# A change to a kernel

A Trainium2 kernel in Tile. Each change is traced through the code before it is run; then its result is given, and at the end why.

## The inputs

From the reference program:

~~~python
kernel_name = 'mk_gnn_preln_d1_gnn_r8_08bc4e'
_drawn_inputs = setup_inputs
def setup_inputs(seed: int=0):
    np.random.seed(seed)
    _w = jnp.asarray
    def _rec_inputs():
        import jax
        import jax.numpy as jnp
        _gk = jax.random.key(seed)
        x = -0.0003713 + 1 * jax.random.normal(jax.random.fold_in(_gk, 1), (12500, 128), jnp.float32)
        _s = jax.random.randint(jax.random.fold_in(_gk, 2), (200000,), 0, 12500, jnp.int32)
        _d = jax.random.randint(jax.random.fold_in(_gk, 3), (200000,), 0, 12500, jnp.int32)
        _loop = jnp.arange(12500, dtype=jnp.int32)
        src = jnp.concatenate([_s, _d, _loop])
        dst = jnp.concatenate([_d, _s, _loop])
        _o = jnp.argsort(dst, stable=True)
        src = src[_o]
        dst = dst[_o]
        edge_attr_48 = -4.21973e-05 + 0.999841 * jax.random.normal(jax.random.fold_in(_gk, 12), (412500, 48), jnp.float32)
        return (x, src, dst, edge_attr_48)
    x, src, dst, edge_attr_48 = _rec_inputs()
    def _L0_gnn_setup():
        import jax, jax.numpy as jnp
        import numpy as np
        N_NODES = 12500
        N_EDGES = 200000
        NODE_DIM = 128
        EDGE_DIM = 48
        GLOBAL_DIM = 64
        N_GRAPHS = 64
        HIDDEN = 256
        key = jax.random.key(seed)
        ks = jax.random.split(key, 9)
        nodes = jax.random.normal(ks[0], (N_NODES, NODE_DIM), dtype=jnp.float32)
        edges = jax.random.normal(ks[1], (N_EDGES, EDGE_DIM), dtype=jnp.float32)
        edge_index = jax.random.randint(ks[2], (2, N_EDGES), 0, N_NODES, dtype=jnp.int64)
        batch = jnp.sort(jax.random.randint(ks[3], (N_NODES,), 0, N_GRAPHS, dtype=jnp.int64))
        graph_globals = jax.random.normal(ks[4], (N_GRAPHS, GLOBAL_DIM), dtype=jnp.float32)
        in_dim = NODE_DIM + EDGE_DIM + GLOBAL_DIM
        s1 = 1.0 / np.sqrt(in_dim)
        s2 = 1.0 / np.sqrt(HIDDEN)
        W1 = jax.random.uniform(ks[5], (in_dim, HIDDEN), minval=-s1, maxval=s1, dtype=jnp.float32)
        b1 = jax.random.uniform(ks[6], (HIDDEN,), minval=-s1, maxval=s1, dtype=jnp.float32)
        W2 = jax.random.uniform(ks[7], (HIDDEN, NODE_DIM), minval=-s2, maxval=s2, dtype=jnp.float32)
        b2 = jax.random.uniform(ks[8], (NODE_DIM,), minval=-s2, maxval=s2, dtype=jnp.float32)
        return {'nodes': nodes, 'edges': edges, 'edge_index': edge_index, 'batch': batch, 'graph_globals': graph_globals, 'W1': W1, 'b1': b1, 'W2': W2, 'b2': b2}
    _L0_gnn_all = _L0_gnn_setup()
    _L0_gnn_in = {k: v for k, v in _L0_gnn_all.items() if k in ('graph_globals', 'W1', 'b1', 'W2', 'b2')}
    del _L0_gnn_all
    return {'x': x, 'src': src, 'dst': dst, 'edge_attr_48': edge_attr_48, 'L0_gnn_graph_globals': _L0_gnn_in['graph_globals'], 'L0_gnn_W1': _L0_gnn_in['W1'], 'L0_gnn_b1': _L0_gnn_in['b1'], 'L0_gnn_W2': _L0_gnn_in['W2'], 'L0_gnn_b2': _L0_gnn_in['b2']}
def setup_inputs(seed=0):
    import zlib
    import numpy as np
    out = dict(_drawn_inputs(seed))
    spreads = {}
    factors = {'L0_gnn_b1': 4.149}
    for name, (base, spread) in spreads.items():
        noise = np.random.default_rng([zlib.crc32(name.encode()), seed]).standard_normal(out[name].shape)
        drawn = base * np.exp(spread * noise) if base else spread * noise
        out[name] = jnp.asarray(drawn.astype(out[name].dtype))
    for name, factor in factors.items():
        out[name] = (out[name] * factor).astype(out[name].dtype)
    return out
~~~

## The kernel

This version passes the check below. Parts that the changes do not touch are left out, as marked.

~~~python
from contextlib import ExitStack
import concourse.bass as bass
import concourse.tile as tile
from concourse import mybir
from concourse.bass import ds
from concourse._compat import with_exitstack
F32 = mybir.dt.float32
I32 = mybir.dt.int32
AF = mybir.ActivationFunctionType
OP = mybir.AluOpType
AX = mybir.AxisListType
DVE = mybir.EngineType.DVE
PSUM = bass.MemoryType.PSUM
P = 128
EPS = 1e-5
@with_exitstack
def kernel_body(
    ctx: ExitStack,
    tc: tile.TileContext,
    x: bass.AP,
    dst: bass.AP,
    edge_attr: bass.AP,
    graph_globals: bass.AP,
    W1: bass.AP,
    b1: bass.AP,
    W2: bass.AP,
    b2: bass.AP,
    out: bass.AP,
):
    nc = tc.nc
    N, D = x.shape
    E, DE = edge_attr.shape
    G = graph_globals.shape[1]
    H = W1.shape[1]
    NH = H // P
    HI = 64
# ... lines 37 to 65 stand in the diff
        assert N % (4 * P) % 2 == 0 and N % (4 * P) <= 2 * P
        blocks.append((0, N % (4 * P) // 2, 2))
        n0 = N % (4 * P)
    while n0 < N:
        r = 4 if N - n0 > 4 * P else 2
# ... lines 71 to 94 stand in the diff
    w2 = const.tile([P, NH, D], F32)
    b1_sb = const.tile([P, NH], F32)
# ... lines 97 to 107 stand in the diff
        k = m - m % 16
# ... lines 109 to 211 stand in the diff
            xv = xt.rearrange("p r d -> p (r d)")[:, :r * D]
            for p0, p1 in by_rows(m):
                nc.sync.dma_start(xv[p0:p1], rows_of(x, a + p0 * r, p1 - p0, r))
            xs[j] = xt
        def stats(j):
            a, m, r = blocks[j]
            st = mp.tile([P, 4, 6], F32, name="st")
            mv = mp.tile([P, 4, 2], F32, name="mv")
            for q in range(r):
                nc.vector.bn_stats(st[:m, q, :], xs[j][:m, q, :])
            for q in range(r):
                nc.vector.bn_aggr(mv[:m, q, :], st[:m, q, :])
            scale[j] = st, mv
        def root(j):
            a, m, r = blocks[j]
            st, mv = scale[j]
            sc = mp.tile([P, 4], F32, name="sc4")
            nc.scalar.activation(sc[:m, :r], mv[:m, :r, 1], AF.Sqrt, bias=eps[:m])
            scale[j] = sc, mv
        def factors(j):
            a, m, r = blocks[j]
            sc, mv = scale[j]
            sh = mp.tile([P, 4], F32, name="sh4")
            nc.vector.reciprocal(sc[:m, :r], sc[:m, :r])
            nc.vector.scalar_tensor_tensor(sh[:m, :r], mv[:m, :r, 0], -1.0, sc[:m, :r], OP.mult, OP.mult)
            scale[j], shift[j] = sc, sh
        def plus_b2(j):
            a, m, r = blocks[j]
            xb = mp.tile([P, 4, D], F32, name="xb", bufs=4)
            nc.gpsimd.tensor_tensor(xb[:m, :r], xs[j][:m, :r], b2_sb[:m, None, :].to_broadcast([m, r, D]), OP.add)
            xbs[j] = xb
        def normal(j):
            a, m, r = blocks[j]
            xn = mp.tile([P, 4, D], F32, name="xn")
            for q in range(r):
                nc.scalar.activation(xn[:m, q], xs[j][:m, q], AF.Relu,
                                     bias=shift[j][:m, q:q + 1], scale=scale[j][:m, q:q + 1])
            ht[j] = xn
        def turn(j):
            a, m, r = blocks[j]
            pt = ps_t.tile([P, 512], F32, name="pt")
            for q in range(r):
                nc.tensor.transpose(pt[:, q * m:(q + 1) * m], ht[j][:m, q], ident[:m, :m])
            ht[j] = pt
        def keep(j):
            a, m, r = blocks[j]
            hT = mp.tile([P, 4 * P], F32, name="hT")
            nc.scalar.copy(hT[:, :m * r].rearrange("d (p r) -> d r p", r=r),
                           ht[j][:, :m * r].rearrange("d (r p) -> d r p", r=r))
            ht[j] = hT
        def bank(j, h):
            n = blocks[j][1] * blocks[j][2]
            small = n <= 256
            if h == 0 or not small:
                banks[j] = ps_h.tile([P, 512], F32, name="ph")
            return n, small, banks[j][:, 256 * h * small:256 * h * small + n]
        def first_h(j):
            for h in range(NH):
                n, small, ph = bank(j, h)
# ... lines 271 to 295 stand in the diff
            for h in range(NH):
                nc.scalar.activation(hids[j][:, h, :r, :m], hids.pop((j, h)).rearrange("h (p r) -> h r p", r=r),
# ... lines 298 to 317 stand in the diff
            nc.gpsimd.dma_start(w1a[HI:K2], W1[D:D + DE])
            nc.gpsimd.dma_start(w1u, W1[D + DE:D + DE + G])
            with nc.allow_non_contiguous_dma(reason="a few hundred numbers, once"):
                nc.gpsimd.dma_start(b1_sb, b1.rearrange("(a p) -> p a", p=P))
                nc.gpsimd.dma_start(u, graph_globals[0:1].rearrange("a g -> g a"))
# ... lines 323 to 473 stand in the diff
                           skip_runtime_bounds_check_because="clamped to 0..1 on the chip")
    with tc.If(isbad >= 1):
        WA = HI
        BA = 100
        assert N % BA == 0
        with tc.tile_pool(name="any", bufs=1) as ap, tc.tile_pool(
            name="ps_any", bufs=1, space=PSUM
        ) as pp:
            lo_row = ap.tile([1, NCH + 1], I32, name="lo_row")
            hi_row = ap.tile([1, NCH + 1], I32, name="hi_row")
            nc.gpsimd.memset(aggT, 0.0)
            def limits(df, rows, c0):
                sp = ap.tile([P, 2], F32, name="sp")
                nc.vector.tensor_reduce(sp[:rows, 0:1], df, AX.X, OP.min)
                nc.vector.tensor_reduce(sp[:rows, 1:2], df, AX.X, OP.max)
                nc.vector.tensor_scalar(sp[:rows], sp[:rows], 0.0, float(N - 1), OP.max, OP.min)
                for s, row in ((0, lo_row), (1, hi_row)):
                    pr = pp.tile([1, P], F32, name="pr")
                    nc.tensor.transpose(pr[:, :rows], sp[:rows, s:s + 1], ident[:rows, :rows])
                    nc.vector.tensor_copy(row[:, c0:c0 + rows], pr[:, :rows])
                return sp
            for c0 in range(0, NCH, P):
                rows = min(P, NCH - c0)
                di = ap.tile([P, CE], I32, name="di2")
                nc.sync.dma_start(di[:rows], dst[c0 * CE:(c0 + rows) * CE].rearrange("(c e) -> c e", e=CE))
                df = ap.tile([P, CE], F32, name="df2")
                nc.vector.tensor_copy(df[:rows], di[:rows])
                sp = limits(df[:rows], rows, c0)
                nc.vector.tensor_scalar(df[:rows], df[:rows], sp[:rows, 0:1], None, OP.subtract)
                dv = df.rearrange("c (p t) -> c t p", t=T)
                for t in range(T):
                    pt = pp.tile([P, P], F32, name="pt2")
                    nc.tensor.transpose(pt[:, :rows], dv[:rows, t, :], ident[:rows, :rows])
                    nc.scalar.copy(rel[:, c0:c0 + rows, t], pt[:, :rows])
            ta = NCH * CE
            d1 = ap.tile([1, TAIL], I32, name="d1")
            nc.sync.dma_start(d1, dst[None, ta:E])
            f1 = ap.tile([1, TAIL], F32, name="f1")
            nc.vector.tensor_copy(f1, d1)
            sp = limits(f1, 1, NCH)
            nc.vector.tensor_scalar(f1, f1, sp[0:1, 0:1], None, OP.subtract)
            for t in range(T):
                pt = pp.tile([P, P], F32, name="pt2")
                nc.tensor.transpose(pt[:TP, :1], f1.rearrange("c (p t) -> c t p", t=T)[:, t, :], ident[:1, :1])
                nc.scalar.copy(relt[:TP, t:t + 1], pt[:TP, :1])
            def windows(e, r_view, c, k):
                lo, hi = [nc.values_load(row[0:1, c], min_val=0, max_val=N - 1,
                                         skip_runtime_bounds_check_because="clamped to 0..N-1 on the chip")
                          for row in (lo_row, hi_row)]
                r = ap.tile([P, T], F32, name="r")
                nc.vector.tensor_scalar(r[:k], r_view, float(WA), None, OP.add)
                with tc.For_i(lo, hi + 1, WA) as at:
# ... lines 526 to 532 stand in the diff
                        nc.tensor.matmul(ps, e[:k, t * DE:(t + 1) * DE], oh[:k, t, :],
                                         start=(t == 0), stop=(t == T - 1))
                    to = aggT[:DE, ds(at + BEFORE, WA)]
                    nc.vector.tensor_tensor(to, to, ps, OP.add)
            with tc.For_i(0, NCH, 1) as c:
# ... lines 538 to 546 stand in the diff
                st = ap.tile([P, 6], F32, name="st2")
                mv = ap.tile([P, 2], F32, name="mv2")
                sc = ap.tile([P, 1], F32, name="sc2")
                sh = ap.tile([P, 1], F32, name="sh2")
                nc.vector.bn_stats(st[:BA], xt[:BA])
                nc.vector.bn_aggr(mv[:BA], st[:BA])
                nc.scalar.activation(sc[:BA], mv[:BA, 1:2], AF.Sqrt, bias=eps[:BA])
                nc.vector.reciprocal(sc[:BA], sc[:BA])
                nc.vector.scalar_tensor_tensor(sh[:BA], mv[:BA, 0:1], -1.0, sc[:BA], OP.mult, OP.mult)
                xn = ap.tile([P, D], F32, name="xn2")
                nc.scalar.activation(xn[:BA], xt[:BA], AF.Relu, bias=sh[:BA], scale=sc[:BA])
                pt = pp.tile([P, P], F32, name="pt2")
                nc.tensor.transpose(pt[:, :BA], xn[:BA], ident[:BA, :BA])
# ... lines 560 to 566 stand in the diff
                    nc.tensor.matmul(ph, w1h[:, h * P:(h + 1) * P], hT, start=True, stop=False)
                    nc.tensor.matmul(ph, w1a[:DE, h * P:(h + 1) * P], ag[:DE], start=False, stop=True)
                    nc.scalar.activation(hid[:, h], ph, AF.Relu, bias=bias[:, h:h + 1])
                po = pp.tile([P, D], F32, name="po2")
                for h in range(NH):
                    nc.tensor.matmul(po[:BA], hid[:, h], w2[:, h], start=(h == 0), stop=(h == NH - 1))
                ot = ap.tile([P, D], F32, name="ot2")
                nc.vector.tensor_tensor(ot[:BA], po[:BA], xt[:BA], OP.add)
                nc.vector.tensor_tensor(ot[:BA], ot[:BA], b2_sb[:BA], OP.add)
                nc.sync.dma_start(out[ds(a, BA)], ot[:BA])
_INS = ["x", "dst", "edge_attr_48", "L0_gnn_graph_globals", "L0_gnn_W1", "L0_gnn_b1", "L0_gnn_W2", "L0_gnn_b2"]
_OUTS = [((12500, 128), "float32")]
def kernel(**inputs):
    import numpy as _np
    import concourse.bacc as _bacc
    import concourse.tile as _tile
    from concourse import mybir as _mybir
    from concourse.bass_utils import run_bass_kernel_spmd as _run
    nc = _bacc.Bacc("TRN2", target_bir_lowering=False, num_devices=1)
    arrays, args = {}, []
    for name in _INS:
        a = _np.ascontiguousarray(inputs[name])
        arrays[f"in_{name}_dram"] = a
        args.append(nc.dram_tensor(f"in_{name}_dram", a.shape, _mybir.dt.from_np(a.dtype), kind="ExternalInput").ap())
    for i, (shape, dtype) in enumerate(_OUTS):
        dt = _mybir.dt.from_np(_np.dtype(dtype))
        args.append(nc.dram_tensor(f"out_{i}_dram", shape, dt, kind="ExternalOutput").ap())
# ... lines 594 to 598 left out
~~~

## The check

Each version is built for the chip and then run in the instruction-level simulator with its race detector on. The run must end, and the outputs must be finite and agree with the reference within bounds. A version can fail by a data race, a semaphore race, a deadlock, NaN or inf, wrong values, a read of memory that it has not written, or a refusal by the build. The simulator fills memory that was never written with NaN and refuses most reads of bytes that still belong to an earlier tile. Tile gives a tile its slot at its first write; tiles of one tag take their slots in the order in which the code first writes them, while other ready work may be reordered; a deadlock over slots is found when the kernel is built. The race detector takes semaphore waits and drains, with what follows from them, as order. Queue order serves between TensorE's matmuls and transposes, except in the row-tile case below; on another engine it does not order a compute instruction's write after an earlier compute instruction's read, whatever the distance. It also counts as data races, when nothing orders them, two engines on one PSUM bank and 32-partition quadrant, reads included; two matmuls from different row tiles of one tiling mode into one bank and quadrant; and two Pool instructions in which different Q7 cores both read or both write the same 16 partitions, the cores being counted from each operand's start partition. A wait on an engine's compute instruction covers its earlier compute instructions. Most reads of SBUF or PSUM bytes last written under another tensor's name are refused, padding included.

## Change 1, to the kernel above

~~~diff
--- before.py
+++ after.py
@@ -37,29 +37,31 @@
     K2 = HI + DE
     T = 6
     CE = P * T
-    CG = 3
-    GE = CG * CE
     W = 32
-    BEFORE, STEP = 40, 24
-    WG = STEP * (CG - 1) + W
+    CH = P // W
+    CS = 2 * CH
+    ES = CS * CE
+    BEFORE, SECOND, WP = 118, 102, 116
+    WG = SECOND + WP
     NCH = E // CE
-    NGF = NCH // CG
+    NSF = NCH // CS
     TAIL = E - NCH * CE
-    assert NCH % CG == 0 and TAIL % T == 0 and 0 < TAIL
+    NS = NSF + 1
+    assert NCH == NSF * CS + 1 and TAIL % T == 0 and 0 < TAIL
     TP = TAIL // T
-    NG = NGF + 1
     PER = 11
-    SPAN = GE * N * PER // E
+    SPAN = ES * N * PER // E
     EACH = -(-SPAN // PER)
-    NGP = -(-NG // PER) * PER
-    HALF = GE * N // (2 * E)
+    NSP = -(-NS // PER) * PER
+    HALF = (2 * CH + 1) * CE * N // (2 * E)
+    LAST = (2 * NCH - 1) * CE * N // (2 * E)
     SLACK = 47
-    def centre(g):
-        return SPAN * (g // PER) + EACH * (g % PER) + HALF
-    def low(g):
-        return max(0, min(N - 1, centre(g) - SLACK))
-    def high(g):
-        return max(0, min(N - 1, centre(g) + SLACK))
+    def centre(s):
+        return SPAN * (s // PER) + EACH * (s % PER) + HALF if s < NSF else LAST
+    def low(s):
+        return max(0, min(N - 1, centre(s) - SLACK))
+    def high(s):
+        return max(0, min(N - 1, centre(s) + SLACK))
     blocks = []
     n0 = 0
     if N % (4 * P):
@@ -71,24 +73,23 @@
         blocks.append((n0, P, r))
         n0 += r * P
     NBL = len(blocks)
-    NS = NG // 2
-    assert NG % 2 == 0
-    ready = [max(g for g in range(NG) if low(g) - BEFORE < a + m * r) // 2 for a, m, r in blocks]
-    parts = [(0, 30)]
+    ready = [max(s for s in range(NS) if low(s) - BEFORE < a + m * r) for a, m, r in blocks]
+    parts = [(0, 4 * CS)]
     while parts[-1][0] + parts[-1][1] < NCH:
         c0 = parts[-1][0] + parts[-1][1]
-        parts.append((c0, min(126, NCH - c0)))
+        parts.append((c0, min(P, NCH - c0)))
     const = ctx.enter_context(tc.tile_pool(name="const", bufs=1))
     rel = const.tile([P, NCH, T], F32)
     relt = const.tile([P, T], F32)
-    aggT = const.tile([DE, N + BEFORE + HI], F32)
-    at_i = const.tile([1, NGP], I32)
+    aggT = const.tile([HI + DE, N + WG], F32)
+    at_i = const.tile([1, NSP], I32)
     bad = const.tile([1, 1], I32)
     ident = const.tile([P, P], F32)
-    iota = const.tile([P, HI], F32)
-    ones = const.tile([P, 1], F32)
+    iota = const.tile([P, P], F32)
+    ones = const.tile([P, P], F32)
     eps = const.tile([P, 1], F32)
     over = const.tile([P, 1], F32)
+    overp = const.tile([P, 1], F32)
     w1h = const.tile([D, H], F32)
     w1a = const.tile([P, H], F32)
     w1u = const.tile([G, H], F32)
@@ -97,11 +98,11 @@
     u = const.tile([G, 1], F32)
     b2_sb = const.tile([P, D], F32)
     bias = const.tile([P, NH], F32)
-    def load_edges(e, c0, n):
+    def load_edges(e, c, n):
         nc.sync.dma_start(
-            e[:, :n], edge_attr[c0 * CE:(c0 + n) * CE].rearrange("(c p t) d -> p c (t d)", p=P, t=T))
+            e[:, :n], edge_attr[c * CE:(c + n) * CE].rearrange("(c p t) d -> p c (t d)", p=P, t=T))
     def load_tail(e):
-        nc.sync.dma_start(e[:TP, 0], edge_attr[NCH * CE:E].rearrange("(p t) d -> p (t d)", t=T))
+        nc.sync.dma_start(e[:TP], edge_attr[NCH * CE:E].rearrange("(p t) d -> p (t d)", t=T))
     def rows_of(ap, a, m, r):
         return ap[a:a + m * r].rearrange("(p r) d -> p (r d)", r=r)
     def by_rows(m):
@@ -109,103 +110,166 @@
         return [(0, k)] + ([(k, m)] if k < m else [])
     fast = ExitStack()
     with fast:
-        ep = fast.enter_context(tc.tile_pool(name="edges", bufs=14))
-        ohp = fast.enter_context(tc.tile_pool(name="oh", bufs=4))
+        ep = fast.enter_context(tc.tile_pool(name="edges", bufs=22))
+        ohp = fast.enter_context(tc.tile_pool(name="oh", bufs=3))
         dp = fast.enter_context(tc.tile_pool(name="dst", bufs=2))
         xp = fast.enter_context(tc.tile_pool(name="x", bufs=4))
         mp = fast.enter_context(tc.tile_pool(name="mlp", bufs=2))
-        ps_agg = fast.enter_context(tc.tile_pool(name="ps_agg", bufs=1, space=PSUM))
+        ps_agg = fast.enter_context(tc.tile_pool(name="ps_agg", bufs=2, space=PSUM))
+        ps_p = fast.enter_context(tc.tile_pool(name="ps_p", bufs=2, space=PSUM))
         ps_t = fast.enter_context(tc.tile_pool(name="ps_t", bufs=1, space=PSUM))
         ps_h = fast.enter_context(tc.tile_pool(name="ps_h", bufs=2, space=PSUM))
         ps_o = fast.enter_context(tc.tile_pool(name="ps_o", bufs=1, space=PSUM))
         one = fast.enter_context(tc.tile_pool(name="once", bufs=1))
-        NACC = 4
-        acc = [ps_agg.tile([P, 512], F32, name=f"ps{i}") for i in range(NACC)]
-        NCK = 2 * len(parts) + 2
+        NCK = 4 * len(parts) + 2
         chk = one.tile([P, NCK + 1], F32)
-        offrow = one.tile([1, 126], F32)
-        off = one.tile([126, 1], F32)
-        mids = one.tile([1, NGP], I32)
-        cen = one.tile([1, NGP], F32)
-        dev = one.tile([1, NGP], F32)
-        devc = one.tile([1, NGP], F32)
-        edges, onehots, xs, scale, shift, xbs, ht, hids, pos, outs = ({} for _ in range(10))
-        banks, dsts, reps = {}, {}, {}
+        cen = one.tile([1, NSP], F32)
+        dev = one.tile([1, NSP], F32)
+        devc = one.tile([1, NSP], F32)
+        pos = one.tile([P, NS, 2], F32)
+        wcol = one.tile([P, 2], F32)
+        wi = one.tile([P, 1], I32)
+        perm = one.tile([P, CH, P // CH], F32)
+        quarter = one.tile([P, CH], F32)
+        same_c = one.tile([P, CH, W], F32)
+        same_h = one.tile([P, P // CH], F32)
+        NSB = 3
+        sums = [one.tile([P, 2, P], F32, name=f"sums{i}") for i in range(NSB)]
+        edges, onehots, places, banks_s, banks_p = ({} for _ in range(5))
+        xs, scale, shift, xbs, ht, hids, pos_o, outs, banks, dsts = ({} for _ in range(10))
         def load_dst(i):
             c0, rows = parts[i]
-            di = dp.tile([126, CE], I32, name="di")
-            md = dp.tile([126, 1], I32, name="md")
-            with nc.allow_non_contiguous_dma(reason="one number a row"):
-                nc.sync.dma_start(
-                    md[:rows],
-                    dst[c0 * CE:(c0 + rows) * CE].rearrange("(g e) -> g e", e=GE)[:, GE // 2:GE // 2 + 1]
-                    .to_broadcast([rows // CG, CG]))
+            di = dp.tile([P, CE], I32, name="di")
             nc.sync.dma_start(di[:rows], dst[c0 * CE:(c0 + rows) * CE].rearrange("(c e) -> c e", e=CE))
-            dsts[i] = di, md
+            dsts[i] = di
         def shift_dst(i):
             c0, rows = parts[i]
-            di, md = dsts[i]
-            sub = dp.tile([126, 1], F32, name="sub")
-            nc.vector.tensor_tensor(sub[:rows], md[:rows], off[:rows], OP.add)
-            df = dp.tile([126, CE], F32, name="df")
+            di = dsts[i]
+            sub = dp.tile([P, 1], F32, name="sub")
+            mid = dp.tile([P, 1], F32, name="mid")
+            nc.vector.tensor_scalar(sub[:rows], di[:rows, CE // 2:CE // 2 + 1], float(-W // 2), None, OP.add)
+            df = dp.tile([P, CE], F32, name="df")
             nc.vector.tensor_scalar(df[:rows], di[:rows], sub[:rows], None, OP.subtract)
-            dsts[i] = df
+            nc.vector.tensor_scalar(mid[:rows], sub[:rows], float(W // 2), None, OP.add)
+            dsts[i] = df, mid
+        def middles(i):
+            c0, rows = parts[i]
+            n = rows // CS
+            s0 = c0 // CS
+            mid = dsts[i][1]
+            a = dp.tile([P, P // CH], F32, name="own")
+            nc.vector.tensor_scalar(a[:rows, :2 * n], same_h[:rows, :2 * n], mid[:rows], None, OP.mult)
+            b = dp.tile([P, P // CS, 2], F32, name="ref")
+            nc.vector.tensor_scalar(
+                b[:rows, :n], perm[:rows, 0].rearrange("k (s h) -> k s h", h=2)[:, :n, 1:2].to_broadcast([rows, n, 2]),
+                mid[:rows], -1.0, OP.mult, OP.mult)
+            pt = ps_t.tile([P, 512], F32, name="pt")
+            nc.tensor.matmul(pt[:, :2 * n], same_c[:rows].rearrange("k c w -> k (c w)"), a[:rows, :2 * n],
+                             start=True, stop=False, skip_group_check=True)
+            nc.tensor.matmul(pt[:, :2 * n], ones[:rows], b[:rows, :n].rearrange("k s h -> k (s h)"),
+                             start=False, stop=True, skip_group_check=True)
+            row = P
+            nc.tensor.matmul(pt[0:1, row:row + n], mid[:rows],
+                             perm[:rows, 0].rearrange("k (s h) -> k s h", h=2)[:, :n, 1], start=False, stop=True,
+                             skip_group_check=True)
+            m = n
+            if i == len(parts) - 1:
+                nc.tensor.matmul(pt[0:1, row + n:row + n + 1], mid[:rows], perm[:rows, 0, 2 * n:2 * n + 1],
+                                 start=False, stop=True, skip_group_check=True)
+                m = n + 1
+            nc.vector.tensor_tensor(pos[:, s0:s0 + n], pt[:, :2 * n].rearrange("p (s h) -> p s h", h=2),
+                                    wcol[:, None, :].to_broadcast([P, n, 2]), OP.add)
+            r = slice(s0, s0 + m)
+            mf = dp.tile([1, P], F32, name="mf")
+            nc.vector.tensor_tensor(dev[:, r], pt[0:1, row:row + m], cen[:, r], OP.subtract)
+            nc.vector.tensor_scalar(devc[:, r], dev[:, r], float(-SLACK), float(SLACK), OP.max, OP.min)
+            nc.vector.tensor_tensor(mf[:, :m], devc[:, r], cen[:, r], OP.add)
+            nc.vector.tensor_scalar(at_i[:, r], mf[:, :m], 0.0, float(N - 1), OP.max, OP.min)
         def spread_dst(i, h):
             c0, rows = parts[i]
-            dv = dsts[i].rearrange("c (p t) -> c t p", t=T)
-            pt = ps_t.tile([P, 512], F32, name="pt")
+            dv = dsts[i][0].rearrange("c (p t) -> c t p", t=T)
+            pool, name = (ps_o, "po") if h and not i else (ps_t, "pt")
+            pt = pool.tile([P, 512], F32, name=name)
             for t in range(3):
                 nc.tensor.transpose(pt[:, t * rows:(t + 1) * rows], dv[:rows, 3 * h + t, :], ident[:rows, :rows])
             nc.scalar.copy(
                 rel[:, c0:c0 + rows, 3 * h:3 * h + 3].rearrange("p c t -> p t c"),
                 pt[:, :3 * rows].rearrange("p (t c) -> p t c", t=3))
-        def outside(v, n, m, col):
+        def outside(v, n, m, col, most=over):
             sc = mp.tile([P, CE], F32, name="sc")
             nc.scalar.activation(sc[:n, :m], v, AF.Relu, scale=-1.0, accum_out=chk[:n, col:col + 1])
-            nc.scalar.activation(sc[:n, :m], v, AF.Relu, bias=over[:n], accum_out=chk[:n, col + 1:col + 2])
+            nc.scalar.activation(sc[:n, :m], v, AF.Relu, bias=most[:n], accum_out=chk[:n, col + 1:col + 2])
         def check_dst(i):
-            rows = parts[i][1]
-            outside(dsts[i][:rows], rows, CE, 2 * i)
-        def load(g):
-            e = ep.tile([P, CG, T * DE], F32, name="e")
-            if g < NGF:
-                load_edges(e, g * CG, CG)
+            c0, rows = parts[i]
+            outside(dsts[i][0][:rows], rows, CE, 4 * i)
+            n, s0 = rows // CS, c0 // CS
+            outside(pos[:, s0:s0 + n].rearrange("p s h -> p (s h)"), P, 2 * n, 4 * i + 2, overp)
+        def load(s):
+            es = []
+            for c in range(0, CS if s < NSF else 2, 2):
+                e = ep.tile([P, 2, T * DE], F32, name="e")
+                if s < NSF:
+                    load_edges(e, s * CS + c, 2)
+                else:
+                    load_edges(e, s * CS, 1)
+                    load_tail(e[:, 1])
+                es += [e[:, 0], e[:, 1]]
+            edges[s] = es
+        def onehot(s):
+            oh = ohp.tile([P, CS * T, W], F32, name="oh")
+            def compare(k, a, b, r):
+                nc.vector.tensor_tensor(
+                    oh[:k, a:b], iota[:k, None, :W].to_broadcast([k, b - a, W]),
+                    r[:, :, None].to_broadcast([k, b - a, W]), OP.is_equal)
+            def chunks(a, b):
+                compare(P, a * T, b * T, rel[:, s * CS + a:s * CS + b, :].rearrange("p c t -> p (c t)"))
+            if s == NSF:
+                chunks(0, 1)
+                compare(TP, T, 2 * T, relt[:TP])
+            elif s < 2:
+                chunks(0, CH)
+                chunks(CH, CS)
             else:
-                load_tail(e)
-            edges[g] = e
-        def onehot(s):
-            oh = ohp.tile([P, 2, CG * T, W], F32, name="oh")
-            n = 2 * CG if 2 * s + 1 < NGF else CG
-            def compare(to, k, m, r):
-                nc.vector.tensor_tensor(
-                    to, iota[:k, None, :W].to_broadcast([k, m, W]), r[:, :, None].to_broadcast([k, m, W]), OP.is_equal)
-            compare(oh.rearrange("p g n w -> p (g n) w")[:, :n * T], P, n * T,
-                    rel[:, 2 * s * CG:2 * s * CG + n, :].rearrange("p c t -> p (c t)"))
-            if n == CG:
-                compare(oh[:TP, 1, :T], TP, T, relt[:TP])
+                chunks(0, CS)
             onehots[s] = oh
         def aggregate(s):
-            es, oh, ps = (edges.pop(2 * s), edges.pop(2 * s + 1)), onehots.pop(s), acc[s % NACC]
-            for i in range(CG * T):
-                c, t = i // T, i % T
-                for h in range(2):
-                    if 2 * s + h < NGF:
-                        k, at, last = P, STEP * c, CG * T
-                    else:
-                        k, at, last = TP, STEP, T
-                    if i < last:
+            es, oh = edges.pop(s), onehots.pop(s)
+            banks_s[s] = ps = ps_agg.tile([P, 2, DE], F32, name="ps")
+            whole = s < NSF
+            for h in range(2) if whole else (1,):
+                for t in range(T):
+                    for q in range(CH) if whole else range(2):
+                        c = CH * h + q if whole else q
+                        k = P if whole or not q else TP
                         nc.tensor.matmul(
-                            ps[HI * h:HI * h + DE, at:at + W], es[h][:k, c, t * DE:(t + 1) * DE], oh[:k, h, i, :],
-                            start=(i == 0), stop=(i == last - 1), skip_group_check=True)
+                            ps[W * q:W * (q + 1), h], oh[:k, c * T + t], es[c][:k, t * DE:(t + 1) * DE],
+                            start=(t == 0 and (h == 0 or not whole)), stop=(t == T - 1), skip_group_check=True)
+        def keep_sums(s):
+            h = slice(0, 2) if s < NSF else slice(1, 2)
+            k = P if s < NSF else 2 * W
+            to = sums[s % NSB].rearrange("p h (u f) -> p h u f", u=2)[:k, h, :, :DE]
+            ps = banks_s.pop(s)
+            nc.scalar.copy(to, ps[:k, h, None, :].to_broadcast([k, h.stop - h.start, 2, DE]))
+        def place_columns(s):
+            po = ohp.tile([P, 2, WP], F32, name="place")
+            nc.vector.tensor_tensor(po, iota[:, None, :WP].to_broadcast([P, 2, WP]),
+                                    pos[:, s, :, None].to_broadcast([P, 2, WP]), OP.is_equal)
+            places[s] = po
+        def place(s):
+            banks_p[s] = pp = ps_p.tile([P, 512], F32, name="pp")
+            po = places.pop(s)
+            whole = s < NSF
+            k = P if whole else 2 * W
+            for h in range(2) if whole else (1,):
+                nc.tensor.matmul(pp[:HI + DE, SECOND * h:SECOND * h + WP], sums[s % NSB][:k, h, :HI + DE], po[:k, h],
+                                 start=(h == 0 or not whole), stop=(h == 1), skip_group_check=True)
         def add(s):
-            for h in range(2):
-                g = 2 * s + h
-                _, v = nc.values_load_multi_w_load_instructions(
-                    at_i[0:1, g:g + 1], engines=[DVE], min_val=low(g), max_val=high(g),
-                    skip_runtime_bounds_check_because="clamped to these on the chip")
-                a, w = (0, WG) if g < NGF else (STEP, W)
-                to = aggT[:DE, ds(v[0] + a, w)]
-                nc.vector.tensor_tensor(to, to, acc[s % NACC][HI * h:HI * h + DE, a:a + w], OP.add)
+            _, v = nc.values_load_multi_w_load_instructions(
+                at_i[0:1, s:s + 1], engines=[DVE], min_val=low(s), max_val=high(s),
+                skip_runtime_bounds_check_because="clamped to these on the chip")
+            a = 0 if s < NSF else SECOND
+            to = aggT[:, ds(v[0] + a, WG - a)]
+            nc.vector.tensor_tensor(to, to, banks_p.pop(s)[:HI + DE, a:WG], OP.add)
         def load_x(j):
             a, m, r = blocks[j]
             xt = xp.tile([P, 4, D], F32, name="xt")
@@ -271,25 +335,16 @@
                 nc.tensor.matmul(ph, w1h[:, h * P:(h + 1) * P], ht[j][:, :n], start=(h == 0 or not small),
                                  stop=False, skip_group_check=True)
                 hids[j, h] = ph
-        def repeat(j):
-            a, m, r = blocks[j]
-            rp = mp.tile([P, 4 * P], F32, name="rp")
-            nc.scalar.copy(rp[HI:K2, :m * r], aggT[:DE, BEFORE + a:BEFORE + a + m * r])
-            reps[j] = rp
         def first_a(j):
             a, m, r = blocks[j]
             n = m * r
-            two = j in reps
             for q in range(0, n, 256):
                 w = min(256, n - q)
                 for h in range(NH):
-                    if h and two:
-                        nc.tensor.matmul(hids[j, h][:, q:q + w], w1a[HI:K2, h * P:(h + 1) * P], reps[j][HI:K2, q:q + w],
-                                         start=False, stop=True, skip_group_check=True)
-                    else:
-                        c = BEFORE + a + q
-                        nc.tensor.matmul(hids[j, h][:, q:q + w], w1a[:DE, h * P:(h + 1) * P], aggT[:DE, c:c + w],
-                                         start=False, stop=True, skip_group_check=True)
+                    c = BEFORE + a + q
+                    k = slice(HI * h, HI * h + DE)
+                    nc.tensor.matmul(hids[j, h][:, q:q + w], w1a[k, h * P:(h + 1) * P], aggT[k, c:c + w],
+                                     start=False, stop=True, skip_group_check=True)
         def relu(j):
             a, m, r = blocks[j]
             hids[j] = mp.tile([P, NH, 4, P], F32, name="hid")
@@ -298,20 +353,20 @@
                                      AF.Relu, bias=bias[:, h:h + 1])
         def second(j):
             a, m, r = blocks[j]
-            pos[j] = ps_o.tile([P, 4, D], F32, name="po")
+            pos_o[j] = ps_o.tile([P, 512], F32, name="po").rearrange("p (r d) -> p r d", r=4)
             for q in range(r):
                 for h in range(NH):
-                    nc.tensor.matmul(pos[j][:m, q], hids[j][:, h, q, :m], w2[:, h], start=(h == 0), stop=(h == NH - 1))
+                    nc.tensor.matmul(pos_o[j][:m, q], hids[j][:, h, q, :m], w2[:, h], start=(h == 0), stop=(h == NH - 1))
         def result(j):
             a, m, r = blocks[j]
             ot = mp.tile([P, 4, D], F32, name="ot", bufs=3)
-            nc.vector.tensor_tensor(ot[:m, :r], pos[j][:m, :r], xbs[j][:m, :r], OP.add)
+            nc.vector.tensor_tensor(ot[:m, :r], pos_o[j][:m, :r], xbs[j][:m, :r], OP.add)
             outs[j] = ot
         def store(j):
             a, m, r = blocks[j]
             ov = outs[j].rearrange("p r d -> p (r d)")[:, :r * D]
             for p0, p1 in by_rows(m):
-                nc.sync.dma_start(rows_of(out, a + p0 * r, p1 - p0, r), ov[p0:p1])
+                nc.gpsimd.dma_start(rows_of(out, a + p0 * r, p1 - p0, r), ov[p0:p1])
         def load_weights():
             nc.gpsimd.dma_start(w1h, W1[0:D])
             nc.gpsimd.dma_start(w1a[0:DE], W1[D:D + DE])
@@ -323,151 +378,148 @@
             nc.gpsimd.dma_start(w2, W2.rearrange("(a p) d -> p a d", p=P))
             nc.gpsimd.dma_start(b2_sb, b2[None, :].to_broadcast([P, D]))
         def bias_of_globals():
-            pb = ps_o.tile([P, 4, D], F32, name="po")
-            pv = pb.rearrange("p r d -> p (r d)")
+            pv = ps_o.tile([P, 512], F32, name="po")
             for h in range(NH):
                 nc.tensor.matmul(pv[:, h:h + 1], w1u[:, h * P:(h + 1) * P], u, start=True, stop=True)
             nc.vector.tensor_tensor(bias, pv[:, :NH], b1_sb, OP.add)
-        def places():
-            mf = one.tile([1, NGP], F32)
-            nc.vector.tensor_copy(mf, mids)
-            nc.vector.tensor_tensor(dev, mf, cen, OP.subtract)
-            nc.vector.tensor_scalar(devc, dev, float(-SLACK), float(SLACK), OP.max, OP.min)
-            nc.vector.tensor_tensor(mf, devc, cen, OP.add)
-            nc.vector.tensor_scalar(at_i, mf, 0.0, float(N - 1), OP.max, OP.min)
         def deviation():
             nc.vector.tensor_tensor(dev, dev, devc, OP.subtract)
             nc.vector.tensor_tensor(devc, dev, dev, OP.mult)
-            nc.vector.tensor_reduce(chk[0:1, NCK:NCK + 1], devc[:, :NG], AX.X, OP.max)
+            nc.vector.tensor_reduce(chk[0:1, NCK:NCK + 1], devc[:, :NS], AX.X, OP.max)
         def tail_dst():
             di = one.tile([P, T], I32)
             md = one.tile([P, 1], I32)
             ta = NCH * CE
+            at = ta - CE // 2
             with nc.allow_non_contiguous_dma(reason="84 numbers, once"):
                 nc.sync.dma_start(di[:TP], dst[ta:E].rearrange("(p t) -> p t", t=T))
-                nc.sync.dma_start(md[:TP], dst[None, ta + TAIL // 2:ta + TAIL // 2 + 1].to_broadcast([TP, 1]))
+                nc.sync.dma_start(md[:TP], dst[None, at:at + 1].to_broadcast([TP, 1]))
             sub = one.tile([P, 1], F32)
-            nc.vector.tensor_scalar(sub[:TP], md[:TP], float(STEP - BEFORE), None, OP.add)
+            nc.vector.tensor_scalar(sub[:TP], md[:TP], float(-W // 4), None, OP.add)
             nc.vector.tensor_scalar(relt[:TP], di[:TP], sub[:TP], None, OP.subtract)
-            outside(relt[:TP], TP, T, 2 * len(parts))
+            outside(relt[:TP], TP, T, 4 * len(parts))
+            nc.vector.tensor_copy(pos[:, NSF], wcol[:, 1:2].to_broadcast([P, 2]))
+            nc.vector.tensor_scalar(pos[W:2 * W, NSF], pos[W:2 * W, NSF], float(W // 4), None, OP.add)
         def verdict():
             worst = one.tile([P, 1], F32)
             nc.vector.tensor_reduce(worst, chk, AX.X, OP.max)
-            pw = ps_o.tile([P, 4, D], F32, name="po")
-            pv = pw.rearrange("p r d -> p (r d)")
-            nc.tensor.matmul(pv[0:1, :1], worst, ones, start=True, stop=True)
+            pv = ps_t.tile([P, 512], F32, name="pt")
+            nc.tensor.matmul(pv[0:1, :1], worst, ones[:, 0:1], start=True, stop=True)
             nc.vector.tensor_scalar(bad, pv[0:1, :1], 0.0, 1.0, OP.max, OP.min)
-        AHEAD = 10
+        AHEAD = 5
         EARLY = 2
+        LAG = 2
         with tc.manual_schedule():
             load_dst(0)
-            nc.gpsimd.memset(mids, 0)
-            with nc.allow_non_contiguous_dma(reason="a number a group, once"):
-                nc.scalar.dma_start(
-                    mids[:, :NGF],
-                    dst[:NGF * GE].rearrange("(a g e) -> a g e", a=1, e=GE)[:, :, GE // 2])
-                nc.scalar.dma_start(
-                    mids[:, NGF:NG], dst[None, NCH * CE + TAIL // 2:NCH * CE + TAIL // 2 + 1])
-            nc.gpsimd.iota(offrow, pattern=[[0, 42], [STEP, CG]], base=-BEFORE, channel_multiplier=0,
-                           allow_small_or_imprecise_dtypes=True)
-            nc.gpsimd.memset(ones, 1.0)
-            nc.gpsimd.memset(ident, 0.0)
+            nc.vector.memset(ident, 0.0)
+            nc.vector.memset(perm, 0.0)
+            nc.vector.memset(ones, 1.0)
             nc.gpsimd.affine_select(out=ident, in_=ident, compare_op=OP.not_equal, fill=1.0, base=0,
                                     pattern=[[-1, P]], channel_multiplier=1)
-            nc.gpsimd.iota(iota, pattern=[[1, HI]], base=0, channel_multiplier=0,
+            nc.gpsimd.iota(iota, pattern=[[1, P]], base=0, channel_multiplier=0,
                            allow_small_or_imprecise_dtypes=True)
-            nc.gpsimd.iota(cen, pattern=[[SPAN, NGP // PER], [EACH, PER]], base=HALF, channel_multiplier=0,
+            nc.gpsimd.affine_select(out=perm, in_=perm, compare_op=OP.not_equal, fill=1.0, base=0,
+                                    pattern=[[-1, CH], [-CH, P // CH]], channel_multiplier=1)
+            nc.gpsimd.iota(wi, pattern=[[0, 1]], base=0, channel_multiplier=1)
+            nc.gpsimd.iota(cen, pattern=[[SPAN, NSP // PER], [EACH, PER]], base=HALF, channel_multiplier=0,
                            allow_small_or_imprecise_dtypes=True)
+            nc.gpsimd.memset(cen[:, NSF:NS], float(LAST))
             ZN = 16
             zw = -(-aggT.shape[1] // ZN)
             def zero(i):
                 nc.gpsimd.memset(aggT[:, i * zw:min((i + 1) * zw, aggT.shape[1])], 0.0)
             zero(0)
-            nc.gpsimd.memset(eps, EPS)
-            nc.gpsimd.memset(over, float(1 - W))
-            nc.gpsimd.memset(chk, 0.0)
+            nc.vector.memset(eps, EPS)
+            nc.vector.memset(over, float(1 - W))
+            nc.vector.memset(overp, float(1 - WP))
+            nc.vector.memset(chk, 0.0)
+            for t in sums:
+                nc.vector.memset(t, 0.0)
             warm = one.tile([P, 1], F32)
             nc.scalar.activation(warm, eps, AF.Sqrt, bias=eps)
-            for ps in acc:
-                nc.vector.memset(ps[:, :WG], 0.0)
-            po = ps_o.tile([P, 4, D], F32, name="po")
-            pv = po.rearrange("p r d -> p (r d)")
-            nc.tensor.matmul(pv[:126, :1], offrow, ones[0:1], start=True, stop=True)
-            nc.vector.tensor_copy(off, pv[:126, :1])
-            for g in range(2):
-                load(g)
             shift_dst(0)
             spread_dst(0, 0)
             spread_dst(0, 1)
+            load(0)
             load_x(0)
+            load(1)
             load_dst(1)
-            for g in range(2, AHEAD):
-                load(g)
+            load(2)
+            load_x(1)
+            for s in range(3, AHEAD):
+                load(s)
             onehot(0)
-            places()
-            for g in range(1, EARLY):
-                onehot(g)
+            nc.vector.tensor_reduce(quarter, perm, AX.X, OP.add)
+            nc.vector.tensor_copy(same_c, quarter[:, :, None].to_broadcast([P, CH, W]))
+            nc.vector.tensor_reduce(same_h, perm.rearrange("k c a -> k a c"), AX.X, OP.add)
+            nc.vector.tensor_single_scalar(wi, wi, W - 1, OP.bitwise_and)
+            nc.vector.tensor_scalar(wcol[:, 0:1], wi, float(SECOND), None, OP.add)
+            nc.vector.tensor_copy(wcol[:, 1:2], wi)
+            onehot(1)
             load_weights()
-            check_dst(0)
             todo = {}
-            def at_step(g, f, *a):
-                todo.setdefault(g, []).append((f, a))
-            start = [r + 2 for r in ready]
-            start[0] += 2
-            at_step(start[0] - 1, bias_of_globals)
-            at_step(2, deviation)
+            def at(s, f, *a):
+                todo.setdefault(s, []).append((f, a))
+            start = [r + LAG + 1 for r in ready]
+            start[0] += 1
+            at(start[0] - 1, bias_of_globals)
+            at(0, middles, 0)
+            at(1, check_dst, 0)
             for i in range(1, len(parts)):
-                need = parts[i][0] // (2 * CG)
-                s0 = max(1, need - 7)
+                need = parts[i][0] // CS
+                s0 = max(1, need - 5)
                 if i > 1:
-                    at_step(max(1, need - 15), load_dst, i)
-                at_step(s0, shift_dst, i)
-                at_step(s0 + 1, spread_dst, i, 0)
-                at_step(s0 + 1, spread_dst, i, 1)
-                at_step(s0 + 2, check_dst, i)
-            at_step(NS - 20, tail_dst)
-            at_step(NS - 10, verdict)
+                    at(max(1, need - 9), load_dst, i)
+                at(s0, shift_dst, i)
+                at(s0, spread_dst, i, 0)
+                at(s0 + 1, spread_dst, i, 1)
+                at(s0 + 2, middles, i)
+                at(s0 + 3, check_dst, i)
+            at(NS - 4, deviation)
+            at(NS - 20, tail_dst)
+            at(NS - 3, verdict)
             for i in range(1, ZN):
-                at_step(max(1, (11 * i - 10) // 2), zero, i)
+                at(max(0, min(s for s in range(NS) if high(s) + WG > i * zw) - 2), zero, i)
             for j in range(NBL):
                 s = start[j]
                 last = NBL - j if j >= NBL - 2 else 0
-                n = max(0, s - 8) if not last else start[NBL - 3] - 5 + last % 2
-                if j:
-                    at_step(max(0, n - 4), load_x, j)
-                at_step(n, stats, j)
-                at_step(n + 1, root, j)
-                at_step(n + 1, factors, j)
-                at_step(n + 2, normal, j)
-                at_step(n + 2, plus_b2, j)
+                if last:
+                    s = start[NBL - 3] - last % 2
+                if j > 1:
+                    at(s - 9, load_x, j)
+                at(s - (4 if j < 2 else 5), stats, j)
+                at(s - (3 if j < 2 else 4), root, j)
+                at(s - 3, factors, j)
+                at(s - 2, normal, j)
+                at(s - 3, plus_b2, j)
                 if not last:
-                    at_step(s - 1, turn, j)
-                    at_step(s - 1, keep, j)
-                    if blocks[j][2] == 4:
-                        at_step(s, repeat, j)
-                    at_step(s, first_h, j)
-                    at_step(s, first_a, j)
-                    at_step(s, relu, j)
-                    at_step(s + 1, second, j)
-                    at_step(s + 2, result, j)
-                    at_step(s + 3, store, j)
-            x1, x2 = NBL - 2, NBL - 1
-            for g, f, j in ((NS - 3, turn, x1), (NS - 3, keep, x1), (NS - 1, turn, x2), (NS - 1, keep, x2),
-                            (NS - 1, first_h, x1), (NS - 1, first_h, x2),
-                            (NS, first_a, x1), (NS, relu, x1), (NS + 1, first_a, x2), (NS + 1, relu, x2),
-                            (NS + 1, second, x1), (NS + 1, result, x1), (NS + 1, store, x1),
-                            (NS + 1, second, x2), (NS + 1, result, x2), (NS + 1, store, x2)):
-                at_step(g, f, j)
+                    at(s - 1, turn, j)
+                    at(s - 1, keep, j)
+                    at(s, first_h, j)
+                    at(s, first_a, j)
+                    at(s, relu, j)
+                    at(s + 1, second, j)
+                    at(s + 2, result, j)
+                    at(s + 2, store, j)
+            x1, x2, h = NBL - 2, NBL - 1, NS + LAG
+            for s, f, j in ((h - 3, turn, x1), (h - 3, keep, x1), (h - 3, turn, x2), (h - 3, keep, x2),
+                            (h - 2, first_h, x1), (h - 2, first_h, x2),
+                            (h - 1, first_a, x1), (h - 1, relu, x1), (h, first_a, x2), (h, relu, x2),
+                            (h, second, x1), (h, result, x1), (h, store, x1),
+                            (h, second, x2), (h, result, x2), (h, store, x2)):
+                at(s, f, j)
             for s in range(max(todo) + 1):
-                for g in (2 * s + AHEAD, 2 * s + AHEAD + 1):
-                    if g < NG:
-                        load(g)
+                if 0 <= s - LAG < NS:
+                    place(s - LAG)
+                    add(s - LAG)
+                if AHEAD <= s + AHEAD - 1 < NS:
+                    load(s + AHEAD - 1)
                 for f, a in todo.get(s, []):
                     f(*a)
                 if s < NS:
                     aggregate(s)
-                if 0 < s <= NS:
-                    add(s - 1)
+                    keep_sums(s)
+                    place_columns(s)
                 if s + EARLY < NS:
                     onehot(s + EARLY)
     isbad = nc.values_load(bad[0:1, 0:1], min_val=0, max_val=1,
@@ -526,7 +578,7 @@
                     at = nc.s_assert_within(at, 0, N - 1, skip_runtime_bounds_check_because="at most hi")
                     nc.vector.tensor_scalar(r[:k], r[:k], float(-WA), None, OP.add)
                     oh = ap.tile([P, T, WA], F32, name="oh2")
-                    nc.vector.tensor_tensor(oh[:k], iota[:k, None, :].to_broadcast([k, T, WA]),
+                    nc.vector.tensor_tensor(oh[:k], iota[:k, None, :WA].to_broadcast([k, T, WA]),
                                             r[:k, :, None].to_broadcast([k, T, WA]), OP.is_equal)
                     ps = pp.tile([DE, WA], F32, name="ps2")
                     for t in range(T):
@@ -538,9 +590,9 @@
                 e = ap.tile([P, T * DE], F32, name="e2")
                 nc.sync.dma_start(e, edge_attr[ds(c * CE, CE)].rearrange("(p t) d -> p (t d)", t=T))
                 windows(e, rel[:, ds(c, 1), :].rearrange("p c t -> p (c t)"), ds(c, 1), P)
-            e = ap.tile([P, 1, T * DE], F32, name="e3")
+            e = ap.tile([P, T * DE], F32, name="e3")
             load_tail(e)
-            windows(e[:, 0], relt[:TP], slice(NCH, NCH + 1), TP)
+            windows(e, relt[:TP], slice(NCH, NCH + 1), TP)
             with tc.For_i(0, N, BA) as a:
                 xt = ap.tile([P, D], F32, name="xt2")
                 nc.sync.dma_start(xt[:BA], x[ds(a, BA)])
@@ -560,7 +612,7 @@
                 hT = ap.tile([P, BA], F32, name="hT2")
                 nc.scalar.copy(hT, pt[:, :BA])
                 ag = ap.tile([P, BA], F32, name="ag2")
-                nc.vector.tensor_copy(ag[:DE], aggT[:, ds(a + BEFORE, BA)])
+                nc.vector.tensor_copy(ag[:DE], aggT[:DE, ds(a + BEFORE, BA)])
                 hid = ap.tile([P, NH, BA], F32, name="hid2")
                 for h in range(NH):
                     ph = pp.tile([P, BA], F32, name="ph2")
~~~

### Trace

1. Hunks in order.
- Constants: CG/GE give way to CH, CS, ES, SECOND, WP, WG, NS, NSP.
- `parts`, `ready` and the const tiles: `aggT` grows to 112 partitions, `iota` and `ones` to P columns.
- Fast pools: `ep` 22, `ohp` 3, `ps_agg` 2, new `ps_p` 2. New `once` tiles are `pos`, `wcol`, `wi`, `perm`, `quarter`, `same_c`, `same_h` and `sums`.
- dst path: `mid` comes from `di`; new `middles` fills `pos`, `dev`, `devc`, `at_i`.
- Edges: `aggregate` is turned round (one-hot stationary), then `keep_sums`, `place_columns`, `place`, `add`.
- `repeat` goes; `first_a` always reads `k = slice(HI*h, HI*h+DE)`.
- `po` is reshaped, and stores move to gpsimd.
- `places` goes, `tail_dst` changes, and the step schedule is new.
- Fallback: slices of `iota` and `aggT`, and the shape of `e`.

2. Constants. NCH = 537, TAIL = 84, CS = 8, NSF = 67, and 67*8+1 = 537. NS = 68, SPAN = 6144/33*11 = 2048, EACH = 187, NSP = 77, HALF = 104, LAST = 12485, WG = 218. Parts are (0,32), (32,128), (160,128), (288,128), (416,121). 77 as 7*11 matches the `cen` pattern. PSUM banks: 2+2+1+2+1 = 8, which fits.

3. Is the placement arithmetic right? `perm[k,c,a]` is 1 where k = c+4a, so `same_c` selects k%4 and `same_h` selects k//4. The first matmul gives the middle of chunk 4j+c, and the second subtracts the middle of chunk 8s+4. A one-hot column w means dst = mid-16+w. The window column is diff+w+102 = dst-ref+118, and BEFORE is 118, so it agrees. The first half runs about 9..110 and the second 0..101, within 0..115. The largest address is 12499+218, inside N+WG.

4. Tail step s = 67. `md` reads dst[ta-384], which is the middle of chunk 536. The tail offset is -8, and `pos[W:2*W, NSF]` gains 8, so columns agree. The part with 121 rows takes `perm[:rows,0,30]`, k = 120, chunk 536. `pos[:, NSF]` is written at step 48, before `place_columns(67)`.

5. Do the written bits serve `aggregate`? Quadrant q starts at h = 0, t = 0, which clears that bank and quadrant. At h = 1 the other 48 columns have clear bits and are overwritten, then accumulated. In the tail both q start in their own quadrant. `sums` gets zeros first, so columns 48..63 of the stationary operand are written. The layout gives rows 0..47 and 64..111 of `aggT` the same sums. This holds.

6. In `middles`, pt[0:1,128:] is written with start=False after the clear by the first matmul, all from row tile 0. Nothing is wrong there.

7. `first_a`: which row tiles and banks? h = 0 reads partitions 0..47 and h = 1 reads 64..111. With 48 rows each, these are 64-row tiles at rows 0 and 64, of one tiling mode. Where do the outputs go? `bank` makes a new tile only `if h == 0 or not small`; for n <= 256 both halves lie in one bank, at columns 0 and 256.

8. Do small blocks occur? N % 512 = 212, so block 0 is (0, 106, 2) with n = 212. The loop makes 23 blocks of r = 4, then two of r = 2 with n = 256. Blocks 0, 24 and 25 are small. For block 0: `hids[0,0]` is ph[:, 0:212] and `hids[0,1]` is ph[:, 256:468], one bank, all four quadrants. `first_a(0)` issues, one directly after the other, a matmul from row tile 0 and one from row tile 64 into it.

9. Does anything order them? Both are TensorE instructions, and the check excludes queue order across row tiles. The Trainium skill's PSUM page says that two TensorE writes from different row tiles of one mode into one bank and quadrant raise a collision or give silently wrong sums. No other engine's instruction lies between them, and the automatic tracking leaves this pair to queue order. The removed lines took the second row tile only `if h and two`, and `repeat` ran only for `blocks[j][2] == 4`, where each h has its own bank. The new line has no such condition. This is a data race.

10. The middle case, block 12, has n = 512: two different `ph` banks, so the two row tiles never share a bank. Only the three small blocks are hit. Block 0: centre(1)-47-118 = 126 < 212 and centre(2) gives 313, so ready = 1 and start = 1+3+1 = 5. The pair runs early, at step 5.

11. Who writes all of `dev`? `middles` writes columns 0..67 only: slices 0..3, 4..19, 20..35, 36..51, 52..67. `deviation` does `tensor_tensor(dev, dev, devc, OP.subtract)` over all 77 columns. The removed `places` wrote all 187 of the old width. Columns 68..76 are never written, so step 64 reads unwritten bytes. The result is not used beyond `devc[:, :NS]`, yet the read stands as a second fault, met later than step 5.

12. Slots at the end. start[23] = 67, block 24 uses s = 67 and block 25 uses 66. `mv` is first written by block 25 at step 61 and by blocks 23 and 24 at step 62; factors(25) is at step 63. Three are live over two buffers, and `sc4` has the same shape. In strict VectorE order, bn_aggr(24) would wait for a later VectorE read. If other ready work moves ahead, factors(25) can free the slot. What `manual_schedule` permits is not shown, so a deadlock remains possible but not established.

13. `check_dst`, `verdict` (step 65 after `deviation` at 64) and the fallback slices read written data. `NCK` = 22 covers tail columns 20 and 21. Stores from gpsimd read SBUF, which is legal.

14. Weighing. The row-tile pair in the shared bank of the small blocks is certain on every schedule and is met at step 5. The unwritten tail of `dev` comes at step 64. The slot question at the end could stop the build first, but only under a strict order that is not shown. The forecast is a data race in `first_a`.

Verdict before the run: it fails with a data race (chance of passing: 7 in 100).

### Result

The version deadlocked.

~~~text
DeadlockException: Deadlock detected!
Tile mv_5912 (needed by I-5915, InstBNStatsAggregate from kernel.py::287) is waiting for a slot of tag 'mv' (without tag= or offset=, a tile's tag is its name) of pool 'mlp' (bufs=2); all of that tag's slots are held by mv_5811, mv_5902.
If the tiles on a line above must be live at the same time, raise bufs= for their tag or give some of them another tag.
  line 646, in kernel: with _tile.TileContext(nc) as tc:
~~~

## Trying a fix

Step 12 found this: `mv_5811` is block 25 (step 61), `mv_5902` block 23, `mv_5912` block 24 (both 62), bufs=2. Repair needs order 24, 23, 25, two steps apart at the ends, which also clears `sc4`, `sh4`, `xn`. Steps 7 to 9 and 11 name faults mended too.

~~~diff
--- before.py
+++ after.py
@@ -343,5 +343,5 @@
                 for h in range(NH):
                     c = BEFORE + a + q
-                    k = slice(HI * h, HI * h + DE)
+                    k = slice(HI * h, HI * h + DE) if n > 256 else slice(0, DE)
                     nc.tensor.matmul(hids[j, h][:, q:q + w], w1a[k, h * P:(h + 1) * P], aggT[k, c:c + w],
                                      start=False, stop=True, skip_group_check=True)
@@ -384,6 +384,6 @@
             nc.vector.tensor_tensor(bias, pv[:, :NH], b1_sb, OP.add)
         def deviation():
-            nc.vector.tensor_tensor(dev, dev, devc, OP.subtract)
-            nc.vector.tensor_tensor(devc, dev, dev, OP.mult)
+            nc.vector.tensor_tensor(dev[:, :NS], dev[:, :NS], devc[:, :NS], OP.subtract)
+            nc.vector.tensor_tensor(devc[:, :NS], dev[:, :NS], dev[:, :NS], OP.mult)
             nc.vector.tensor_reduce(chk[0:1, NCK:NCK + 1], devc[:, :NS], AX.X, OP.max)
         def tail_dst():
@@ -485,5 +485,5 @@
                 last = NBL - j if j >= NBL - 2 else 0
                 if last:
-                    s = start[NBL - 3] - last % 2
+                    s = start[NBL - 3] + 3 - 2 * last
                 if j > 1:
                     at(s - 9, load_x, j)
~~~

Block 24 now runs `stats` at 61, block 23 at 62, block 25 at 63, just after `factors(24)`; `normal(25)` at 66 follows `turn(23)`. Small blocks keep both halves in row tile 0, and `deviation` reads written columns only. `load_x(25)` at 59 waits for `normal(21)` at 60, which needs no later load. No memory is added, but SBUF comes near its 208 KiB, and a hidden race remains possible. Chance of passing: 73 in 100.

The patched version passed the check.

The run confirms that the build now orders every instruction and that the check passes; the version was not run on a chip. It cures the deadlock by moving blocks 24 and 25. "Repair needs order 24, 23, 25" is too strong: it is one workable order. Small blocks give up the second row tile for h = 1. The hunks for `first_a` and `deviation` were not tested alone.

## Why change 1 failed

The rule comes from the message: tiles of one tag that must be live together need as many slots. It decides the case because the third `bn_aggr` waits for a read issued later on its own engine, VectorE.

Before the change, `n` was `s - 8` for block 23 and `start[NBL - 3] - 5 + last % 2` for the last two, with `factors` at `n + 1`. So block 23's tile was released before the last two were written, and at most two were live.

On a chip. The build stops while the instructions are being ordered, so no program exists and nothing reaches a chip.

The trace in hindsight. Step 12 held the real cause with the right numbers, then set it aside: "If other ready work moves ahead, factors(25) can free the slot." That was assumed. Everything sits under `with tc.manual_schedule():`, and the steps are laid out by hand through `todo`. The step rightly saw that `sc4` has the same shape, but did not follow it to the same end: its freeing read, `normal(25)` at step 64, is issued behind the waiting write, `root` at step 63, on one engine, ScalarE.

Step 14 ranked wrongly: a slot deadlock ends the build, so it comes before any race at step 5 or unwritten read at step 64. Both faults it ranked ahead rest on sound counts: block 0 has n = 212 with both halves in one bank, and `dev` has 77 columns with 68 written. The failing run stopped before either, so neither is shown by a run; the patched version has neither.

To carry over. When a hand-ordered step table gives the last blocks their own offsets, list each tag's first write and last read by step and count live tiles against `bufs`. If the freeing read is issued after the waiting write on the same engine, expect the build to stop before any race is met.
